# A change to a kernel

A Trainium2 kernel in raw Bass. Each change is traced through the code before it is run; then its result is given, and at the end why.

## The inputs

From the reference program:

~~~python
kernel_name = 'mk_vit_tower_d1_tok_img768_r4_48a25b'
~~~

The reference program's inputs, by name, type and shape:

~~~text
x: float32 [64, 3, 96, 96]
L0_tok_conv_w: float32 [192, 3, 16, 16]
L0_tok_conv_b: float32 [192]
L0_tok_pos_table: float32 [1024, 192]
L0_attn_Wq: float32 [192, 192]
L0_attn_Wk: float32 [192, 192]
L0_attn_bk: float32 [192]
L0_attn_Wv: float32 [192, 192]
L0_attn_bv: float32 [192]
L0_attn_gq: float32 [192]
L0_attn_gk: float32 [192]
L0_attn_Wo: float32 [192, 192]
L0_attn_bo: float32 [192]
L0_ffn_Ws: float32 [192, 9]
L0_ffn_bs: float32 [9]
L0_ffn_W1: float32 [9, 192, 768]
L0_ffn_b1: float32 [9, 768]
L0_ffn_W2: float32 [9, 768, 192]
L0_ffn_b2: float32 [9, 192]
~~~

## The kernel

This version passes the check below. Parts that the changes do not touch are left out, as marked.

~~~python
from contextlib import ExitStack
import concourse.bass as bass
from concourse import mybir
F32 = mybir.dt.float32
I32 = mybir.dt.int32
ALU = mybir.AluOpType
ACT = mybir.ActivationFunctionType
AX = mybir.AxisListType
P = 128
IMAGES, CHANNELS, SIDE = 64, 3, 96
PATCH = 16
GRID = SIDE // PATCH
SEQ = GRID * GRID
TOKENS = IMAGES * SEQ
TILES = TOKENS // P
D = 192
DB = D - P
# ... lines 18 to 27 stand in the diff
EXPERTS = 9
EPS = 1e-5
GROUPS = (TOKENS + (EXPERTS - 1) * (P - 1)) // P
AHEAD = 10
EARLY_ROWS = 4
ROW = D + 2
STEP_IMAGES = 2
ROW_PARTS = ((0, 2), (2, 8), (8, TILES))
STEPS = IMAGES // STEP_IMAGES
BASES_FIRST = 12
PAIR_STEPS = STEPS // 2
SPREAD_LAG, SCORE_LAG, WEIGH_LAG = 6, 7, 8
MIXER_START = TILES + 2
PATCH_END = WEIGH_LAG + PAIR_STEPS
STEP_TOKENS = STEP_IMAGES * SEQ
K3 = TRIPLE * SEQ
TE = TILES * EXPERTS
POS_TABLE_SIDE = 32
# ... lines 46 to 59 stand in the diff
    with ExitStack() as ctx:
        def sb(name, cols, dt=F32):
            return ctx.enter_context(nc.sbuf_tensor(name, [P, cols], dt))
        def sem(name):
            return ctx.enter_context(nc.semaphore(name))
        bank = [ctx.enter_context(nc.psum_tensor(f"bank{i}", [P, 512], F32)) for i in range(4)]
        score_banks = [ctx.enter_context(nc.psum_tensor(f"score_banks{i}", [P, 2 * 512], F32)) for i in range(2)]
        bank += [score_banks[i // 2][:, i % 2 * 512:i % 2 * 512 + 512] for i in range(4)]
        W1A = sb("W1A", EXPERTS * DFF)
        W1B = sb("W1B", EXPERTS * DFF)
        W2 = sb("W2", EXPERTS * FC * D)
        B2 = sb("B2", EXPERTS * D)
# ... lines 72 to 74 left out
        WO = sb("WO", 2 * D)
        WR = sb("WR", 2 * EXPERTS)
        NEGHALF = sb("NEGHALF", 2)
        LOG = sb("LOG", TE)
# ... lines 79 to 81 left out
        IDS = sb("IDS", TILES, I32)
        SLOT_ROWS = sb("SLOT_ROWS", 2 * GROUPS)
        ID = [sb(f"ID{i}", 1, I32) for i in range(2)]
        GROUP_EXPERT = sb("GROUP_EXPERT", GROUPS, I32)
        def const(name, rows=P):
            a, b = CONSTS[name]
            return CST[0:rows, a:b]
# ... lines 89 to 95 left out
        PT = [cut(KC * P) for _ in range(2)]
        CW = cut(KC * D)
        WQKV = [cut(3 * D) for _ in range(2)]
        XN = [cut(D) for _ in range(2)]
        QKN = [cut(4 * P) for _ in range(2)]
        VST = [cut(D) for _ in range(2)]
        marks[0] = 0
        HT = [cut(DFF) for _ in range(2)]
# ... lines 104 to 111 left out
        RT = cut(8 * TE)
        RINGS = sb("RINGS", 3600)
        def ring(at, n):
            return [RINGS[:, at + i * n:at + (i + 1) * n] for i in range(2)]
        nk, ns = 2 * STEP_IMAGES * K3, STEP_IMAGES * TRIPLES * SEQ
        KR = ring(0, nk)
# ... lines 118 to 121 left out
        XT = [sb(f"XT{i}", 2 * P) for i in range(2)]
        V2 = [sb(f"V2{i}", STEP_IMAGES * D) for i in range(2)]
        VS = [sb(f"VS{i}", STEP_IMAGES * TRIPLES * DB) for i in range(2)]
        NP2 = STEP_IMAGES * TRIPLES
        MX = sb("MX", NP2)
        SM = sb("SM", NP2)
# ... lines 128 to 133 stand in the diff
        MVH = [sb(f"MVH{i}", 2) for i in range(2)]
        MVQK = [sb(f"MVQK{i}", 4) for i in range(2)]
        RSH = [sb(f"RSH{i}", 1) for i in range(2)]
        RSQK = [sb(f"RSQK{i}", 2) for i in range(2)]
        VE = sb("VE", 3)
        CB = sb("CB", D)
        SMALL = sb("SMALL", 16 * TILES)
        SMALLE = sb("SMALLE", 8 * EXPERTS)
        GCMP = sb("GCMP", GROUPS * EXPERTS)
# ... lines 143 to 154 left out
        gains_in = sem("gains_in")
        conv_w_in = sem("conv_w_in")
        qkv_w_in = sem("qkv_w_in")
        mixer_w_in = sem("mixer_w_in")
        expert_w_in = sem("expert_w_in")
        patch_in = [sem(f"patch_in{i}") for i in range(2)]
# ... lines 161 to 166 stand in the diff
        h_stats = sem("h_stats")
        h_aggr = sem("h_aggr")
        h_rstd = sem("h_rstd")
        xn_ready = sem("xn_ready")
        h_plus_xn = sem("h_plus_xn")
# ... lines 172 to 191 left out
        denom = sem("denom")
# ... lines 193 to 239 left out
        def two_by_two(e, step, lags, tiles, after=None, counts=None, start=0, outside=0):
            counts = counts or [tiles] * len(lags)
            last = max(lags)
            end = max(lag + count for lag, count in zip(lags, counts))
            first = max(last + 2, outside)
# ... lines 245 to 255 left out
        def one_by_one(step, lags, tiles, after=None, counts=None, start=0):
# ... lines 257 to 263 left out
        def _(sp):
            def h_rows(t0, t1):
                return slice(t0 * D, t1 * D)
            def load_rows(part):
                t0, t1 = ROW_PARTS[part]
                sp.dma_start(H[:, h_rows(t0, t1)], pos[:, h_rows(t0, t1)]).then_inc(pos_in[part], 16)
            sp.dma_start(PT[0], patches[0]).then_inc(patch_in[0], 16)
            sp.dma_start(CW, conv_w).then_inc(conv_w_in, 16)
            sp.dma_start(CB[:], conv_b).then_inc(pos_in[0], 16)
# ... lines 273 to 280 stand in the diff
                sp.dma_start(PT[par], patches[bass.ds(t, 1)].rearrange("a p n -> (a p) n")).then_inc(patch_in[par], 16)
            def store_v(t, par):
                sp.wait_ge(v_copied, t + 1)
                sp.dma_start(v_dram[bass.ds(t * P, P)], VST[par]).then_inc(v_stored[par], 16)
            def load_up(e):
                cols = bass.ds(e * DFF, DFF)
                sp.dma_start(W1A[:, cols], w1[:, cols]).then_inc(expert_w_in, 16)
                sp.dma_start(W1B[0:DB + 1, cols], w1_rest[:, cols]).then_inc(expert_w_in, 16)
            def load_down(e):
                cols = bass.ds(e * FC * D, FC * D)
                sp.dma_start(W2[:, cols], w2[:, cols]).then_inc(expert_w_in, 16)
            def v2_load(p, i, k):
                sp.wait_ge(v_stored[0], 16 * (i + (k + 2) // 2 + 1))
                sp.wait_ge(v_stored[1], 16 * (i + (k + 1) // 2 + 1))
                for par in range(2):
                    a = 2 * p + par
                    if k >= 1:
                        sp.wait_ge(vs_ready, a - 1)
                    for copy in range(TRIPLE):
                        sp.dma_start(V2[par][copy * SEQ:copy * SEQ + SEQ, :].rearrange("p (n d) -> p n d", n=STEP_IMAGES),
                                     v_by_image[:, bass.ds(a * STEP_IMAGES, STEP_IMAGES), :]).then_inc(v2_in[par], 16)
            def load_step(i, ks):
# ... lines 303 to 311 stand in the diff
                    t, par, half = tile_at(i, kp)
                    load_patch(t, par)
                if kv is not None:
                    t, par, half = tile_at(i, kv)
                    store_v(t, par)
# ... lines 317 to 321 left out
            two_by_two(sp, load_step, (0, 4, SPREAD_LAG + 2, TILES - EXPERTS), TILES,
                       counts=(TILES, TILES, PAIR_STEPS, EXPERTS))
            sp.dma_start(B2[:], b2).then_inc(expert_w_in, 16)
            def store_base(t):
                sp.wait_ge(base_ready, t + 1)
                sp.dma_start(out[t * P:t * P + P], BASE[t % 4]).then_inc(out_stored[t % 4], 16)
            for t in range(BASES_FIRST):
                store_base(t)
            sp.wait_ge(scattered, 16 * TILES)
            for r in range(2):
                sp.dma_start(XF[r], packed[r * P:r * P + P]).then_inc(xr_in[r], 16)
            sp.dma_start(SLOT_ROWS[:, :].rearrange("p (g w) -> p g w", w=2),
# ... lines 334 to 336 left out
            def load_group(i, ks):
                n, par, half = tile_at(i, ks[0])
                sp.wait_ge(ffn_t_done, n - 1)
                sp.dma_start(XF[par], packed[bass.ds(n * P, P)]).then_inc(xr_in[par], 16)
            two_by_two(sp, load_group, (0,), GROUPS, start=2)
            for ring4 in range(4):
                sp.wait_ge(out_stored[ring4], 16 * len(range(ring4, TILES, 4)))
            for par in range(2):
                sp.wait_ge(y_added[par], 16 * len(range(par, GROUPS, 2)))
        @block.tensor
        def _(pe):
            ident = const("ident")
            def conv(i, k):
# ... lines 350 to 353 left out
                for c in range(KC):
                    last = pe.matmul(bank[0][:, 0:D], PT[par][:, c * P:c * P + P], CW[:, c * D:c * D + D],
                                     start=c == 0, stop=c == KC - 1)
                last.then_inc(conv_done, 1)
            def transpose_tile(src, dst):
                pe.transpose(dst[:, 0:P], src[:, 0:P], ident)
                return pe.transpose(dst[0:DB, P:2 * P], src[:, P:D], ident)
# ... lines 361 to 365 left out
                if k >= 3:
                    pe.wait_ge(qkT_copied, t - 2)
                transpose_tile(XN[par], bank[1]).then_inc(xt_transposed, 1)
            weighed, projected = [0], [0]
            def project(i, k):
# ... lines 371 to 377 stand in the diff
                x = XT[par]
                pe.matmul(bank[2][:, 0:2 * D], x[:, 0:P], WQKV[0][:, 0:2 * D], start=True, stop=False)
                pe.matmul(bank[2][:, 0:2 * D], x[0:DB + 1, P:2 * P], WQKV[1][0:DB + 1, 0:2 * D], start=False, stop=True).then_inc(qk_done, 1)
                if k >= 1:
                    pe.wait_ge(v_copied, t)
                if weighed[0]:
                    pe.wait_ge(o_copied, weighed[0])
                pe.matmul(bank[3][:, 0:D], x[:, 0:P], WQKV[0][:, 2 * D:3 * D], start=True, stop=False)
                pe.matmul(bank[3][:, 0:D], x[0:DB + 1, P:2 * P], WQKV[1][0:DB + 1, 2 * D:3 * D], start=False, stop=True).then_inc(v_done, 1)
                projected[0] = t + 1
            def transpose_qk(i, k):
# ... lines 389 to 391 left out
                for j in range(4):
                    last = pe.transpose(bank[1][:, j * P:j * P + P], QKN[par][:, j * P:j * P + P], ident)
                last.then_inc(qkT_done, 1)
            def scores(p, par, k):
# ... lines 396 to 399 left out
                for c in range(2):
                    for n in range(STEP_IMAGES):
                        m, to = c * STEP_IMAGES + n, (n * 2 + c) * SEQ
                        for b in range(2):
                            rows = slice(b * DB, b * DB + TW)
                            queries = QK[rows, c * TOKENS + a * STEP_TOKENS + n * SEQ:c * TOKENS + a * STEP_TOKENS + (n + 1) * SEQ]
                            last = pe.matmul(score_banks[par][0:K3, b * 512 + to:b * 512 + to + SEQ],
                                             KR[par][rows, m * K3:(m + 1) * K3], queries, start=True, stop=True)
                last.then_inc(scores_done, 1)
            def weigh_v(p, par):
                a = 2 * p + par
                pe.wait_ge(vs_ready, a + 1)
                pe.wait_ge(v_copied, projected[0])
                if a >= 1:
                    pe.wait_ge(o_copied, a)
                weighed[0] = a + 1
                for c in range(2):
                    for n in range(STEP_IMAGES):
                        for b in range(2):
                            at = (n * TRIPLES + 2 * c + b) * DB
                            m = b * 2 * STEP_IMAGES + n * 2 + c
                            col = D + c * STEP_TOKENS + n * SEQ
                            last = pe.matmul(bank[3][b * DB:b * DB + DB, col:col + SEQ], VS[par][0:K3, at:at + DB],
                                             PR[par][0:K3, m * SEQ:(m + 1) * SEQ], start=True, stop=True)
                last.then_inc(pv_done, 1)
            def patch_step(i, ks):
                kc, kq, kp, kx, k_scores, k_weigh = ks
# ... lines 427 to 430 left out
                if k_weigh is not None:
                    weigh_v(tile_at(i, k_weigh)[0], 0)
                if kq is not None:
                    transpose_qk(i, kq)
                if k_scores is not None:
# ... lines 436 to 450 stand in the diff
                    pe.wait_ge(h2_added, t)
                o = OR[par]
                pe.matmul(bank[0][:, 0:D], o[0:OROWS, 0:P], WO[0:OROWS, 0:D], start=True, stop=False)
                pe.matmul(bank[0][:, 0:D], o[0:OROWS + 1, P:2 * P], WO[0:OROWS + 1, D:2 * D], start=False, stop=True).then_inc(w_done, 1)
            def ffn_up(n, x, first, rest, guard):
                for c in range(FC):
# ... lines 457 to 460 left out
                    last = pe.matmul(bank[3 + g][:, at:at + P], rest[0:DB + 1, c * P:c * P + P], x[0:DB + 1, P:2 * P],
                                     start=False, stop=True)
                    if c % (FC // 2) == FC // 2 - 1:
                        last.then_inc(f1_done, 1)
            def ffn_down(n, par, expert, guard):
                if guard:
                    pe.wait_ge(y_used, n - 1)
                for c in range(FC):
                    if c % (FC // 2) == 0:
                        pe.wait_ge(gelu_done, 2 * n + 1 + c // (FC // 2))
                    last = pe.matmul(bank[6 + par][:, 0:D], HT[par][:, c * P:c * P + P], W2[:, bass.ds((expert * FC + c) * D, D)],
                                     start=c == 0, stop=c == FC - 1)
                last.then_inc(y_done, 1)
            def route(t, par, guard):
# ... lines 475 to 479 left out
                pe.matmul(bank[2][:, 0:EXPERTS], x[:, 0:P], WR[:, 0:EXPERTS], start=True, stop=False)
                pe.matmul(bank[2][:, 0:EXPERTS], x[0:DB + 1, P:2 * P], WR[0:DB + 1, EXPERTS:2 * EXPERTS],
# ... lines 482 to 488 left out
            def mixer_step(i, ks):
                kw, k1, kr, kf, kh = ks
                if kf is not None:
                    t, par, half = tile_at(i, kf)
                    if kf == 0:
                        pe.wait_ge(v_copied, TILES)
                        pe.wait_ge(expert_w_in, 16 * (3 * EXPERTS + 1))
# ... lines 496 to 519 left out
            def count_ranks(s):
                if s == TILES + 1:
                    pe.wait_ge(chosen, 1)
                    onehot = RT[:, 0:TE]
                    pe.wait_ge(h2_added, TILES)
                    pe.matmul(bank[0][:, 0:TE], const("before"), onehot, start=True, stop=True)
                    pe.matmul(bank[2][:, 0:TE], const("ones"), onehot, start=True, stop=True).then_inc(ranks_done, 1)
            mixer_lags = (0, 1, 2, AHEAD, AHEAD + 1)
            def mixer_beside(s):
                if s >= MIXER_START:
                    mixer_step(0, stages(s - MIXER_START, mixer_lags, [TILES] * 5))
                if s == PATCH_END - 1:
                    weigh_v(PAIR_STEPS - 1, 1)
            pe.sem_inc(qkT_done, 2)
            pe.wait_ge(conv_w_in, 16)
            one_by_one(patch_step, (0, 4, 2, 1, SCORE_LAG, WEIGH_LAG), TILES,
                       counts=(TILES,) * 4 + (PAIR_STEPS,) * 2, after=mixer_beside)
            two_by_two(pe, mixer_step, mixer_lags, TILES, count_ranks, start=PATCH_END - MIXER_START)
            def group_step(i, ks):
# ... lines 539 to 546 left out
                if kh is not None:
                    n, par, half = tile_at(i, kh)
                    expert = pe.value_load(GROUP_EXPERT[0:1, bass.ds(n, 1)], min_val=0, max_val=EXPERTS - 1)
                    ffn_down(TILES + n, par, expert, True)
            pe.wait_ge(groups_ready, 1)
            pe.wait_ge(set_up, 6)
            two_by_two(pe, group_step, (0, 1, 2), GROUPS)
        @block.scalar
        def _(act):
            def copy_xt(dst, src):
                act.activation(dst[:, 0:P], src[:, 0:P], ACT.Copy)
                return act.activation(dst[0:DB, P:2 * P], src[0:DB, P:2 * P], ACT.Copy)
            def exp_scores(p, par, k):
                a = 2 * p + par
                act.wait_ge(s_shifted, a + 1)
                if k >= 1:
                    act.wait_ge(pv_done, a - 1)
                act.activation(PR[par][0:K3, :], SB[par][0:K3, :], ACT.Exp, scale=HD ** -0.5).then_inc(exp_done, 1)
            def copy_o(p, par):
                a = 2 * p + par
                act.wait_ge(pv_done, a + 1)
                o = QK[0:OROWS, 0:2 * TOKENS].rearrange("p (c n) -> p c n", c=2)
                act.activation(o[:, :, bass.ds(a * STEP_TOKENS, STEP_TOKENS)],
                               bank[3][0:OROWS, D:D + 2 * STEP_TOKENS].rearrange("p (c n) -> p c n", c=2),
                               ACT.Copy).then_inc(o_copied, 1)
            def patch_step(i, ks):
                kx, kv, kq, k_exp, k_o = ks
                if k_exp is not None:
                    exp_scores(tile_at(i, k_exp)[0], 0, k_exp)
                if k_o is not None:
                    copy_o(tile_at(i, k_o)[0], 0)
                if kq is not None:
                    t, par, half = tile_at(i, kq)
                    act.wait_ge(qkT_done, t + 3)
# ... lines 581 to 594 stand in the diff
                    t, par, half = tile_at(i, kx)
                    act.wait_ge(xt_transposed, t + 1)
                    if kx >= 2:
                        act.wait_ge(v_done, t - 1)
                    copy_xt(XT[par], bank[1]).then_inc(xt_copied, 1)
            def gelu(n, par, guard):
# ... lines 601 to 605 left out
            def mixer_step(i, ks):
                ko, kx, kg = ks
                if kg is not None:
                    t, par, half = tile_at(i, kg)
                    gelu(t, par, kg >= 2)
                if ko is not None:
# ... lines 612 to 618 stand in the diff
                    if ko >= 2:
                        act.wait_ge(w_done, t - 1)
                    o = QK[0:OROWS, 0:2 * TOKENS].rearrange("p (c n) -> p c n", c=2)
                    act.activation(OR[par][0:OROWS, :].rearrange("p (c n) -> p c n", c=2), o[:, :, bass.ds(t * P, P)],
                                   ACT.Copy).then_inc(or_ready, 1)
                if kx is not None:
# ... lines 625 to 630 left out
            def exp_logits(s):
                if s == TILES + 2:
                    act.wait_ge(log_shifted, 1)
                    act.activation(RT[:, 3 * TE:4 * TE], RT[:, 2 * TE:3 * TE], ACT.Exp).then_inc(log_exp, 1)
# ... lines 635 to 638 left out
            two_by_two(act, patch_step, (1, 2, 4, SCORE_LAG, WEIGH_LAG), TILES,
                       counts=(TILES,) * 3 + (PAIR_STEPS,) * 2, after=mixer_beside)
# ... lines 641 to 655 left out
            two_by_two(act, group_step, (0, 1), GROUPS)
        @block.vector
        def _(dve):
            def norm(dst, src, mv, rstd):
                return dve.tensor_scalar(dst, src, mv[:, 0:1], rstd, ALU.subtract, ALU.mult)
            for par in range(2):
# ... lines 662 to 668 stand in the diff
                    p = tile_at(i, k_share)[0]
                    a = 2 * p + d
                    dve.wait_ge(exp_done, a + 1)
                    dve.reduce_sum(SM[0:K3, :], PR[d][0:K3, :].rearrange("p (m q) -> p m q", q=SEQ), axis=AX.X).then_inc(denom, 1)
                if k_max is not None:
                    b = 2 * tile_at(i, k_max)[0] + m
                    dve.wait_ge(scores_done, b + 1)
                    scored = score_banks[m][0:K3, :].rearrange("p (b n) -> p b n", b=2)[:, :, 0:ns // 2]
                    scored = scored.rearrange("p b (m q) -> p b m q", q=SEQ)
                    top = MX[0:K3, :].rearrange("p (b m) -> p b m", b=2)
                    dve.reduce_max(top, scored, axis=AX.X).then_inc(max_ready, 1)
                if k_share is not None:
                    dve.wait_ge(denom, 3 * a + 1)
                    dve.reciprocal(RC[0:K3, :], SM[0:K3, :]).then_inc(denom, 1)
                if k_max is not None:
                    dve.wait_ge(max_ready, b + 1)
                    dve.tensor_tensor(SB[m][0:K3, :].rearrange("p (b m q) -> p b m q", b=2, q=SEQ), scored,
                                      top.unsqueeze(3).to_broadcast([K3, 2, NP2 // 2, SEQ]), ALU.subtract).then_inc(s_shifted, 1)
                if k_share is not None:
# ... lines 688 to 697 stand in the diff
                    t, par, half = tile_at(i, kn)
                    dve.wait_ge(h_rstd, t + 1)
                    if kn >= 2:
                        dve.wait_ge(xt_transposed, t - 1)
                        dve.wait_ge(h_plus_xn, t - 1)
                    norm(XN[par], H[:, bass.ds(t * D, D)], MVH[par], RSH[par][:, 0:1]).then_inc(xn_ready, 1)
                if kq is not None:
                    t, par, half = tile_at(i, kq)
                    dve.wait_ge(qk_rstd, t + 1)
                    dve.wait_ge(qkT_done, t + 1)
                    for j in range(2):
                        padded = QKN[par][:, 2 * j * P:2 * (j + 1) * P].rearrange("p (t w) -> p t w", t=TRIPLES)[:, :, 0:TW]
                        last = norm(padded, bank[2][:, j * D:j * D + D].rearrange("p (t w) -> p t w", t=TRIPLES),
                                    MVQK[par][:, 2 * j:2 * j + 2], RSQK[par][:, j:j + 1])
# ... lines 712 to 720 stand in the diff
                if kh is not None:
                    t, par, half = tile_at(i, kh)
                    if kh in (2, 4, 6, 8):
                        dve.wait_ge(h_set, t // 2 + 1)
                    elif kh == 10:
# ... lines 726 to 728 left out
                    dve.tensor_tensor(h, bank[0][:, 0:D], h, ALU.add).then_inc(h_added, 1)
# ... lines 730 to 736 left out
                if ks_ is not None:
                    t, par, half = tile_at(i, ks_)
                    dve.wait_ge(qk_done, t + 1)
                    for j in range(2):
                        last = dve.bn_stats(STQK[:, 6 * j:6 * j + 6], bank[2][:, j * D:j * D + D])
                    last.then_inc(qk_stats, 1)
                    dve.wait_ge(qk_stats, t + 1)
                    ride(dve)
                    for j in range(2):
                        last = dve.bn_aggr(MVQK[par][:, 2 * j:2 * j + 2], STQK[:, 6 * j:6 * j + 6])
                    last.then_inc(qk_aggr, 1)
            def mixer_step(i, ks):
                kw, kl, kh = ks
                if kw == PATCH_END - MIXER_START:
                    dve.wait_ge(o_copied, STEPS)
                    for par in range(2):
                        dve.memset(XTF[par][DB:DB + 1, P:2 * P], 1.0).then_inc(set_up, 1)
                if kw is not None:
# ... lines 755 to 757 left out
                    dve.tensor_copy(XN2T[DB:DB + 1, bass.ds(t * 2 * P + P, P)], const("ones")[DB:DB + 1])
                    dve.wait_ge(w_done, t + 1)
                    h = H[:, bass.ds(t * D, D)]
                    dve.tensor_tensor(h, bank[0][:, 0:D], h, ALU.add).then_inc(h2_added, 1)
# ... lines 762 to 767 left out
                if kl is not None:
                    t, par, half = tile_at(i, kl)
                    dve.wait_ge(router_done, t + 1)
                    dve.tensor_copy(LOG[:, bass.ds(t * EXPERTS, EXPERTS)], bank[2][:, 0:EXPERTS]).then_inc(log_copied, 1)
# ... lines 772 to 784 left out
                if kh is not None:
                    t, par, half = tile_at(i, kh)
                    dve.wait_ge(y_done, t + 1)
                    dve.tensor_tensor(COMMON[:, :, bass.ds(t * (D // 2), D // 2)],
                                      bank[6 + par][:, 0:D].rearrange("p (g n) -> p g n", g=2),
                                      B2[:, 0:D].rearrange("p (g n) -> p g n", g=2), ALU.add).then_inc(y_used, 1)
# ... lines 791 to 795 left out
            def te(n):
                return RT[:, n * TE:n * TE + TE]
            def by_tile(ap):
                return ap.rearrange("p (t e) -> p t e", e=EXPERTS)
            def by_expert(ap):
                return ap.rearrange("p (e t) -> p e t", t=TILES)
            def over_e(ap):
                return ap.unsqueeze(2).to_broadcast([P, TILES, EXPERTS])
            def over_t(ap):
                return ap.unsqueeze(1).to_broadcast([P, TILES, EXPERTS])
            def small(n):
                return SMALL[:, n * TILES:n * TILES + TILES]
            def per_e(n):
                return SMALLE[:, n * EXPERTS:n * EXPERTS + EXPERTS]
            onehot, scratch, shifted, exped = te(0), te(1), te(2), te(3)
            top, total, prob, inverse, is0, keep, pick = (small(n) for n in range(7))
            counts, running, before = te(4), te(5), te(6)
            def choose():
                dve.wait_ge(log_copied, TILES)
                then(dve.reduce_max(top, by_tile(LOG[:, :]), axis=AX.X))
                dve.tensor_tensor(by_tile(shifted), by_tile(LOG[:, :]), over_e(top), ALU.subtract).then_inc(log_shifted, 1)
                then(dve.tensor_tensor(by_tile(scratch), by_tile(LOG[:, :]), over_e(top), ALU.is_equal))
                then(dve.tensor_tensor(by_tile(scratch), by_tile(scratch), over_t(const("first")), ALU.mult))
                then(dve.reduce_max(pick, by_tile(scratch), axis=AX.X))
                dve.tensor_tensor(by_tile(onehot), over_t(const("first")), over_e(pick), ALU.is_equal).then_inc(chosen, 1)
            def shares():
                dve.wait_ge(log_exp, 1)
                then(dve.reduce_sum(total, by_tile(exped), axis=AX.X))
# ... lines 824 to 826 left out
                then(dve.tensor_tensor(inverse, prob, inverse, ALU.mult))
                then(dve.tensor_scalar(keep, prob, -1.0, 1.0, ALU.mult, ALU.add))
                then(dve.tensor_tensor(inverse, inverse, keep, ALU.subtract))
                then(dve.tensor_tensor(inverse, inverse, is0, ALU.mult))
                then(dve.tensor_tensor(KEEP1[:, :], keep, inverse, ALU.add))
                then(dve.tensor_tensor(inverse, prob, is0, ALU.mult))
                then(dve.tensor_tensor(SHARE[:, :], prob, inverse, ALU.subtract))
                dve.wait_ge(xn2_saved, TILES)
                for place, t0, t1 in ((XN2_EARLY, 0, EARLY_ROWS), (XN2_LATE, EARLY_ROWS, TILES)):
                    rows = place.rearrange("p (t w) -> p t w", w=ROW)
                    dve.tensor_copy(rows[:, :, D], SHARE[:, t0:t1])
                    last = dve.tensor_copy(rows[:, :, D + 1].bitcast(I32), IDS[:, t0:t1])
                last.then_inc(rows_tagged, 1)
            def slots():
                dve.wait_ge(ranks_done, 1)
                then(dve.tensor_copy(by_expert(counts), bank[2][:, 0:TE].rearrange("p (t e) -> p e t", e=EXPERTS)))
                then(dve.tensor_tensor_scan(running, const("keep"), counts, 0.0, ALU.mult, ALU.add))
                then(dve.tensor_tensor(before, running, counts, ALU.subtract))
                then(dve.tensor_tensor(by_expert(scratch), by_expert(running)[:, :, TILES - 1].unsqueeze(2).to_broadcast([P, EXPERTS, TILES]),
                                       const("thresholds").unsqueeze(1).to_broadcast([P, EXPERTS, TILES]), ALU.is_gt))
                then(dve.reduce_sum(per_e(0), by_expert(scratch), axis=AX.X))
                then(dve.memset(per_e(0)[:, 0:1], 0.0))
                then(dve.tensor_tensor_scan(per_e(1), const("ones")[:, 0:EXPERTS], per_e(0), 0.0, ALU.mult, ALU.add))
                then(dve.tensor_tensor(per_e(2), per_e(1), per_e(0), ALU.subtract))
                then(dve.tensor_scalar(per_e(3), per_e(2), float(P), None, ALU.mult))
                then(dve.tensor_tensor(by_expert(before), by_expert(before), per_e(3).unsqueeze(2).to_broadcast([P, EXPERTS, TILES]), ALU.add))
                then(dve.tensor_tensor(by_tile(scratch), bank[0][:, 0:TE].rearrange("p (t e) -> p t e", e=EXPERTS),
                                       before.rearrange("p (e t) -> p t e", t=TILES), ALU.add))
                then(dve.tensor_tensor(scratch, scratch, onehot, ALU.mult))
                then(dve.reduce_sum(top, by_tile(scratch), axis=AX.X))
                then(dve.tensor_scalar(pick, by_tile(onehot)[:, :, 0], float(GROUPS * P), None, ALU.mult))
                then(dve.tensor_tensor(top, top, pick, ALU.add))
                dve.tensor_copy(SLOT[:, :], top).then_inc(slots_ready, 1)
            def group_experts():
                cmp = GCMP[0:1, :].rearrange("p (g e) -> p g e", e=EXPERTS)
                then(dve.tensor_tensor(cmp, per_e(1)[0:1, :].unsqueeze(1).to_broadcast([1, GROUPS, EXPERTS]),
                                       const("groups", 1).unsqueeze(2).to_broadcast([1, GROUPS, EXPERTS]), ALU.is_le))
                then(dve.reduce_sum(SMALL[0:1, 8 * TILES:8 * TILES + GROUPS], cmp, axis=AX.X))
                dve.tensor_scalar(GROUP_EXPERT[0:1, :], SMALL[0:1, 8 * TILES:8 * TILES + GROUPS], float(EXPERTS - 1), None,
                                  ALU.min).then_inc(groups_ready, 1)
            def copy_w1(n, par, guard):
                expert = dve.value_load(GROUP_EXPERT[0:1, bass.ds(n, 1)], min_val=0, max_val=EXPERTS - 1)
# ... lines 869 to 872 left out
                dve.tensor_copy(W1R[par][0:DB + 1, DFF:2 * DFF], W1B[0:DB + 1, cols]).then_inc(w1_copied, 1)
            def base(t):
                if t >= 4:
                    dve.wait_ge(out_stored[t % 4], 16 * (t // 4))
                dve.scalar_tensor_tensor(out=BASE[t % 4].rearrange("p (g n) -> p g n", g=2),
                                         in0=COMMON[:, :, t * (D // 2):(t + 1) * (D // 2)], scalar=KEEP1[:, t:t + 1],
                                         in1=H[:, t * D:t * D + D].rearrange("p (g n) -> p g n", g=2),
                                         op0=ALU.mult, op1=ALU.add).then_inc(base_ready, 1)
# ... lines 881 to 893 left out
            def mixer_beside(s):
                if s == MIXER_START - 1:
                    dve.wait_ge(v_done, TILES)
                    for par in range(2):
                        dve.memset(OR[par][P - 32:P, P:2 * P], 1.0).then_inc(set_up, 1)
                    dve.wait_ge(h_plus_xn, TILES)
                if s >= MIXER_START:
# ... lines 901 to 907 stand in the diff
                if kw is not None:
                    n, par, half = tile_at(i, kw)
                    copy_w1(n, par, True)
                if kh is not None:
                    n, par, half = tile_at(i, kh)
                    expert = dve.value_load(GROUP_EXPERT[0:1, bass.ds(n, 1)], min_val=0, max_val=EXPERTS - 1)
# ... lines 914 to 916 left out
                    dve.tensor_tensor(YR[par], bank[6 + par][:, 0:D], B2[:, bass.ds(expert * D, D)], ALU.add).then_inc(y_used, 1)
# ... lines 918 to 920 left out
                    dve.tensor_scalar(YR[par], YR[par], SLOT_ROWS[:, bass.ds(n * 2, 1)], None, ALU.mult).then_inc(y_scaled, 1)
            two_by_two(dve, group_step, (0, 2), GROUPS, start=2)
        @block.gpsimd
        def _(pool):
            pool.memset(NEGHALF[:, :], -0.5).then_inc(zeroed, 1)
            def add_bias(t0, t1):
                h = H[:, t0 * D:t1 * D].rearrange("p (t d) -> p t d", d=D)
                pool.tensor_tensor(h, h, CB[:, :].unsqueeze(1).to_broadcast([P, t1 - t0, D]), ALU.add).then_inc(h_set, 1)
            pool.wait_ge(pos_in[0], 32)
            add_bias(0, 2)
            def spread(p, par, k):
# ... lines 932 to 934 left out
                for c in range(2):
                    keys = QK[:, bass.ds((2 + c) * TOKENS + a * STEP_TOKENS, STEP_TOKENS)].rearrange("p (n k) -> p n k", k=SEQ)
                    shape = [P, STEP_IMAGES, TRIPLE, SEQ]
                    last = pool.tensor_tensor(KR[par][:, c * nk // 2:(c + 1) * nk // 2].rearrange("p (n h k) -> p n h k", h=TRIPLE, k=SEQ),
                                              keys.unsqueeze(2).to_broadcast(shape),
                                              GM[:, c * TRIPLE:(c + 1) * TRIPLE].unsqueeze(1).unsqueeze(3).to_broadcast(shape), ALU.mult)
                last.then_inc(kr_ready, 1)
            def share(p, par):
                a = 2 * p + par
                pool.wait_ge(denom, 3 * a + 3)
                pool.wait_ge(v2_in[par], 16 * TRIPLE * (p + 1))
                pool.tensor_tensor(VS[par][0:K3, :].rearrange("p (m w) -> p m w", w=DB)[:, :, 0:TW].rearrange("p m (h d) -> p m h d", d=HD),
                                   V2[par][0:K3, :].rearrange("p (m h d) -> p m h d", h=TRIPLE, d=HD),
                                   R2[par][0:K3, :].rearrange("p (m h) -> p m h", h=TRIPLE).unsqueeze(3).to_broadcast([K3, NP2, TRIPLE, HD]),
                                   ALU.mult).then_inc(vs_ready, 1)
# ... lines 950 to 956 left out
            def patch_step(i, ks):
# ... lines 958 to 960 left out
                if kx is not None:
# ... lines 962 to 964 left out
                    pool.tensor_tensor(h, h, XN[par], ALU.add).then_inc(h_plus_xn, 1)
# ... lines 966 to 971 left out
                if kh is not None:
# ... lines 973 to 977 left out
                    pool.tensor_scalar(VE[:, 0:1], MVH[par][:, 1:2], EPS, None, ALU.add).then_inc(ve_h, 1)
# ... lines 979 to 984 left out
                if kq is not None:
# ... lines 986 to 990 left out
                    pool.tensor_scalar(VE[:, 1:3], MVQK[par].rearrange("p (j s) -> p j s", s=2)[:, :, 1], EPS, None, ALU.add).then_inc(ve_qk, 1)
# ... lines 992 to 1001 left out
            def zero_packed():
                zeros = RINGS[:, 4 * DFF - ROW:4 * DFF]
                pool.wait_ge(o_copied, STEPS)
                pool.memset(zeros[:, 0:D + 1], 0.0).then_inc(zeroed, 1)
                pool.memset(zeros[:, D + 1:ROW].bitcast(I32), TOKENS).then_inc(zeroed, 1)
                pool.wait_ge(zeroed, 3)
                pool.dma_start(packed.rearrange("(g p) d -> p g d", p=P),
                               zeros.unsqueeze(1).to_broadcast([P, GROUPS, ROW])).then_inc(packed_zeroed, 16)
            def mixer_step(i, ks):
                kh, = ks
                if kh is not None:
# ... lines 1013 to 1017 left out
                    pool.tensor_scalar(VE[:, 0:1], MVH[par][:, 1:2], EPS, None, ALU.add).then_inc(ve_h, 1)
# ... lines 1019 to 1023 left out
                    rows = xn2_rows(t)[:, 0:D] if isinstance(t, int) else XN2_LATE[:, bass.ds((t - EARLY_ROWS) * ROW, D)]
                    pool.tensor_copy(rows, XR[par]).then_inc(xn2_saved, 1)
# ... lines 1026 to 1029 left out
            two_by_two(pool, patch_step, (0, 2, 1, SPREAD_LAG, SCORE_LAG, WEIGH_LAG), TILES,
                       counts=(TILES,) * 3 + (PAIR_STEPS,) * 3, after=mixer_beside)
# ... lines 1032 to 1036 left out
            for t in range(TILES):
                pool.indirect_dma_start(packed, bass.IndirectOffsetOnAxis(ap=SLOT[:, t:t + 1], axis=0),
                                        xn2_rows(t), None,
                                        bounds_check=GROUPS * P - 1, oob_is_err=False).then_inc(scattered, 16)
            def group_step(i, ks):
# ... lines 1042 to 1051 left out
                pool.indirect_dma_start(out, bass.IndirectOffsetOnAxis(ap=ID[par][:, 0:1], axis=0), YR[par], None,
                                        bounds_check=TOKENS - 1, oob_is_err=False,
                                        compute_op=ALU.add).then_inc(y_added[par], 16)
# ... lines 1055 to 1057 left out
            two_by_two(pool, group_step, (0,), GROUPS)
def _consts(np):
    c = np.zeros((P, NCONST), np.float32)
    def put(name, value):
        a, b = CONSTS[name]
        c[:, a:b] = value
    put("ident", np.eye(P))
    put("before", np.triu(np.ones((P, P)), 1))
    put("ones", 1.0)
    put("first", np.arange(EXPERTS, 0, -1))
    put("thresholds", np.arange(TILES) * P)
# ... lines 1069 to 1076 stand in the diff
    at = np.searchsorted(edges, np.arange(0.0, 1.0 - 1e-06, 1.0 / GRID, dtype=np.float32), side="right")
    return (at[:, None] * POS_TABLE_SIDE + at).reshape(-1)
def kernel(**inputs):
    import numpy as np
    import concourse.bacc as _bacc
    from concourse.bass_utils import run_bass_kernel_spmd as _run
    g = {k: np.asarray(v) for k, v in inputs.items()}
    def with_row(w, b):
        return np.concatenate([w, b[None]], axis=0)
# ... lines 1086 to 1102 stand in the diff
        "conv_w": g["L0_tok_conv_w"].reshape(D, KC, P).transpose(2, 1, 0).reshape(P, KC * D),
# ... lines 1104 to 1111 stand in the diff
        "w2": g["L0_ffn_W2"].reshape(EXPERTS, FC, P, D).transpose(2, 0, 1, 3).reshape(P, EXPERTS * FC * D),
        "b2": np.tile(g["L0_ffn_b2"].reshape(1, -1), (P, 1)),
        "consts": _consts(np),
        "ids": np.arange(TOKENS, dtype=np.int32).reshape(TILES, P).T,
    }
    arrays = {f"in_{k}": np.ascontiguousarray(v) for k, v in arrays.items()}
    nc = _bacc.Bacc("TRN2", target_bir_lowering=False, num_devices=1)
    args = [nc.dram_tensor(k, v.shape, mybir.dt.from_np(v.dtype), kind="ExternalInput").ap() for k, v in arrays.items()]
    out = nc.dram_tensor("out", (TOKENS, D), F32, kind="ExternalOutput").ap()
    vit_kernel(nc, *args, out)
    r = _run(nc, [arrays], core_ids=[0])
    return r.results[0]["out"].reshape(IMAGES, SEQ, D)
~~~

## The check

Each version is built for the chip and then run in the instruction-level simulator with its race detector on. The run must end, and the outputs must be finite and agree with the reference within bounds. A version can fail by a data race, a semaphore race, a deadlock, NaN or inf, wrong values, a read of memory that it has not written, or a refusal by the build. The simulator fills memory that was never written with NaN and refuses most reads of bytes that still belong to an earlier tile. The race detector takes semaphore waits and drains, with what follows from them, as order. Queue order serves between TensorE's matmuls and transposes, except in the row-tile case below; on another engine it does not order a compute instruction's write after an earlier compute instruction's read, whatever the distance. It also counts as data races, when nothing orders them, two engines on one PSUM bank and 32-partition quadrant, reads included; two matmuls from different row tiles of one tiling mode into one bank and quadrant; and two Pool instructions in which different Q7 cores both read or both write the same 16 partitions, the cores being counted from each operand's start partition. A wait on an engine's compute instruction covers its earlier compute instructions. Most reads of SBUF or PSUM bytes last written under another tensor's name are refused, padding included.

## Change 1, to the kernel above

~~~diff
--- before.py
+++ after.py
@@ -18,10 +18,12 @@
 PIXELS = CHANNELS * PATCH * PATCH
 KC = PIXELS // P
 HEADS, HD = 12, 16
+HEADS_A = P // HD
 TRIPLE = 3
 TRIPLES = HEADS // TRIPLE
 TW = TRIPLE * HD
 OROWS = P - HD
+CLEARED = 6
 DFF = 768
 FC = DFF // P
 FH = DFF // 2
@@ -46,14 +48,14 @@
 CONSTS = {}
 _at = 0
 for _name, _n in (("ident", P), ("before", P), ("ones", P), ("first", EXPERTS), ("thresholds", TILES),
-                  ("groups", GROUPS), ("keep", TE), ("heads", TRIPLE),
-                  ("places", TRIPLE)):
+                  ("groups", GROUPS), ("keep", TE), ("heads_a", HEADS_A), ("heads_b", HEADS - HEADS_A),
+                  ("parity", 2)):
     CONSTS[_name] = (_at, _at + _n)
     _at += _n
 NCONST = _at
 def tile_at(i, k):
     return 2 * i + k, k % 2, i + k // 2
-def vit_kernel(nc, patches, conv_w, conv_b, pos, w_qkv, w_o, gains, w_router, w1, w1_rest, w2, b2, consts, ids, out):
+def vit_kernel(nc, patches, conv_w, conv_b, pos, w_qkv, w_o, gq, gk, w_router, w1, w1_rest, w2, b2, consts, ids, out):
     packed = nc.dram_tensor("packed_tokens", (GROUPS * P, ROW), F32, kind="Internal").ap()
     v_dram = nc.dram_tensor("v_rows", (TOKENS, D), F32, kind="Internal").ap()
     v_by_image = v_dram.rearrange("(n k) d -> k n d", k=SEQ)
@@ -128,6 +130,8 @@
         RC = sb("RC", NP2)
         R2 = [sb(f"R2{i}", TRIPLE * NP2) for i in range(2)]
         GAIN = sb("GAIN", 4)
+        HM = sb("HM", TRIPLE)
+        PM = sb("PM", TRIPLE)
         GM = sb("GM", 2 * TRIPLE)
         STH = sb("STH", 6)
         STQK = sb("STQK", 12)
@@ -161,6 +165,7 @@
         gains_ready = sem("gains_ready")
         set_up = sem("set_up")
         cleared = sem("cleared")
+        masks = sem("masks")
         h_set = sem("h_set")
         conv_done = sem("conv_done")
         h_added = sem("h_added")
@@ -273,8 +278,12 @@
             load_rows(0)
             sp.dma_start(PT[1], patches[1]).then_inc(patch_in[1], 16)
             sp.dma_start(CST[:], consts).then_inc(consts_in, 16)
-            sp.dma_start(WQKV[0], w_qkv[0:P]).then_inc(qkv_w_in, 16)
-            sp.dma_start(WQKV[1][0:DB + 1], w_qkv[P:D + 1]).then_inc(qkv_w_in, 16)
+            for rows, n in ((slice(0, P), P), (slice(P, D + 1), DB + 1)):
+                w = WQKV[rows.start // P][0:n]
+                sp.dma_start(w[:, 0:D], w_qkv[rows, 0:D]).then_inc(qkv_w_in, 16)
+                sp.dma_start(w[:, D:D + P], w_qkv[rows, D + DB:2 * D]).then_inc(qkv_w_in, 16)
+                sp.dma_start(w[:, D + P:2 * D], w_qkv[rows, D:D + DB]).then_inc(qkv_w_in, 16)
+                sp.dma_start(w[:, 2 * D:3 * D], w_qkv[rows, 2 * D:3 * D]).then_inc(qkv_w_in, 16)
             load_rows(1)
             def load_patch(t, par):
                 sp.wait_ge(conv_done, t - 1)
@@ -303,9 +312,14 @@
                 kp, kv, k2, ke = ks
                 if kp == 4:
                     load_rows(2)
-                    sp.dma_start(GAIN[:], gains).then_inc(gains_in, 16)
+                    sp.wait_ge(cleared, CLEARED)
+                    for j, g in enumerate((gq, gk)):
+                        halves = g.rearrange("(c b r) o -> b r (c o)", c=2, b=2)
+                        for b in range(2):
+                            sp.dma_start(GAIN[b * DB:b * DB + TW, 2 * j:2 * j + 2], halves[b]).then_inc(gains_in, 16)
                 if kp == 7:
-                    for dst, src in ((WO[:], w_o), (WR[:, 0:EXPERTS], w_router[0:P]), (WR[0:DB + 1, EXPERTS:2 * EXPERTS], w_router[P:D + 1])):
+                    for dst, src in (*((WO[t % 2 * DB:t % 2 * DB + TW, t // 2 * D:t // 2 * D + D], w_o[t * TW:(t + 1) * TW]) for t in range(TRIPLES)),
+                                     (WO[OROWS:OROWS + 1, D:2 * D], w_o[D:D + 1]), (WR[:, 0:EXPERTS], w_router[0:P]), (WR[0:DB + 1, EXPERTS:2 * EXPERTS], w_router[P:D + 1])):
                         sp.dma_start(dst, src).then_inc(mixer_w_in, 16)
                     sp.dma_start(IDS[:], ids).then_inc(mixer_w_in, 16)
                 if kp is not None and kp >= 2:
@@ -371,7 +385,7 @@
                 t, par, half = tile_at(i, k)
                 pe.wait_ge(xt_copied, t + 1)
                 if k == 0:
-                    pe.wait_ge(qkv_w_in, 32)
+                    pe.wait_ge(qkv_w_in, 128)
                     pe.wait_ge(set_up, 2)
                 if k >= 1:
                     pe.wait_ge(qk_normed, t)
@@ -436,15 +450,15 @@
                     scores(tile_at(i, k_scores)[0], 1, k_scores)
                 if kp is not None:
                     project(i, kp)
+                if k_weigh is not None and k_weigh != PAIR_STEPS - 1:
+                    weigh_v(tile_at(i, k_weigh)[0], 1)
                 if kx is not None:
                     transpose_xn(i, kx)
-                if k_weigh is not None and k_weigh != PAIR_STEPS - 1:
-                    weigh_v(tile_at(i, k_weigh)[0], 1)
             def project_o(i, k):
                 t, par, half = tile_at(i, k)
                 pe.wait_ge(or_ready, t + 1)
                 if k == 0:
-                    pe.wait_ge(mixer_w_in, 16 * 4)
+                    pe.wait_ge(mixer_w_in, 16 * 8)
                     pe.wait_ge(set_up, 4)
                     pe.wait_ge(h_added, TILES)
                 if k >= 1:
@@ -581,14 +595,14 @@
                     qk = QK[:, :].rearrange("p (j n) -> p j n", j=4)
                     act.activation(qk[:, :, bass.ds(t * P, P)], bank[1][:, 0:4 * P].rearrange("p (j n) -> p j n", j=4),
                                    ACT.Copy).then_inc(qkT_copied, 1)
+                if k_exp is not None:
+                    exp_scores(tile_at(i, k_exp)[0], 1, k_exp)
                 if kv is not None:
                     t, par, half = tile_at(i, kv)
                     act.wait_ge(v_done, t + 1)
                     if kv >= 2:
                         act.wait_ge(v_stored[par], 16 * half)
                     act.activation(VST[par], bank[3][:, 0:D], ACT.Copy).then_inc(v_copied, 1)
-                if k_exp is not None:
-                    exp_scores(tile_at(i, k_exp)[0], 1, k_exp)
                 if k_o is not None:
                     copy_o(tile_at(i, k_o)[0], 1)
                 if kx is not None:
@@ -612,7 +626,6 @@
                     t, par, half = tile_at(i, ko)
                     if ko == 0:
                         act.wait_ge(v_done, TILES)
-                        act.wait_ge(set_up, 4)
                     if ko <= AHEAD:
                         last = ((t + 1) * P - 1) // STEP_TOKENS
                         act.wait_ge(o_copied, last + 1)
@@ -662,7 +675,9 @@
                 dve.memset(XT[par][DB:DB + 1, P:2 * P], 1.0).then_inc(set_up, 1)
                 dve.memset(QKN[par], 0.0).then_inc(cleared, 1)
                 dve.memset(VS[par][:, :], 0.0).then_inc(cleared, 1)
-            dve.wait_ge(cleared, 4)
+            for t in (GAIN, WO):
+                dve.memset(t[:, :], 0.0).then_inc(cleared, 1)
+            dve.wait_ge(cleared, CLEARED)
             dve.wait_ge(h_set, 1)
             def attention_step(i, m, k_max, d, k_share):
                 if k_share is not None:
@@ -688,10 +703,12 @@
                     dve.wait_ge(denom, 3 * a + 2)
                     if k_share >= 1:
                         dve.wait_ge(vs_ready, a - 1)
+                    if k_share == 0:
+                        dve.wait_ge(masks, 4)
                     shape = [K3, 2, NP2 // 2, TRIPLE]
                     dve.tensor_tensor(R2[d][0:K3, :].rearrange("p (m b h) -> p b m h", b=2, h=TRIPLE),
                                       RC[0:K3, :].rearrange("p (b m) -> p b m", b=2).unsqueeze(3).to_broadcast(shape),
-                                      const("places", K3).unsqueeze(1).unsqueeze(1).to_broadcast(shape), ALU.mult).then_inc(denom, 1)
+                                      PM[0:K3, :].unsqueeze(1).unsqueeze(1).to_broadcast(shape), ALU.mult).then_inc(denom, 1)
             def patch_step(i, ks):
                 kh, kn, ks_, kq, k_max, k_share = ks
                 if kn is not None:
@@ -712,9 +729,15 @@
                     last.then_inc(qk_normed, 1)
                 if kh == 4:
                     dve.wait_ge(consts_in, 16)
-                    dve.wait_ge(gains_in, 16)
+                    dve.wait_ge(gains_in, 64)
+                    heads = const("heads_a")
+                    dve.tensor_tensor(HM[:, :], heads[:, 0:TRIPLE], heads[:, DB // HD:DB // HD + TRIPLE], ALU.add).then_inc(masks, 1)
+                    dve.tensor_copy(PM[0:K3, 0:2], const("parity", K3)).then_inc(masks, 1)
+                    dve.reduce_sum(PM[0:K3, 2:3], const("parity", K3), axis=AX.X).then_inc(masks, 1)
+                    dve.wait_ge(masks, 3)
+                    dve.tensor_scalar(PM[0:K3, 2:3], PM[0:K3, 2:3], -1.0, 1.0, ALU.mult, ALU.add).then_inc(masks, 1)
                     for c in range(2):
-                        last = dve.tensor_scalar(GM[:, c * TRIPLE:(c + 1) * TRIPLE], const("heads"), GAIN[:, c:c + 1],
+                        last = dve.tensor_scalar(GM[:, c * TRIPLE:(c + 1) * TRIPLE], HM[:, :], GAIN[:, c:c + 1],
                                                  GAIN[:, 2 + c:3 + c], ALU.mult, ALU.mult)
                     last.then_inc(gains_ready, 1)
                 attention_step(i, 0, k_max, 1, k_share)
@@ -901,7 +924,7 @@
                     mixer_step(0, stages(s - MIXER_START, mixer_lags, [TILES] * 3))
             two_by_two(dve, patch_step, (0, 1, 2, 3, SCORE_LAG, WEIGH_LAG), TILES,
                        counts=(TILES,) * 4 + (PAIR_STEPS,) * 2, after=mixer_beside)
-            dve.wait_ge(mixer_w_in, 16 * 4)
+            dve.wait_ge(mixer_w_in, 16 * 8)
             two_by_two(dve, mixer_step, mixer_lags, TILES, after_routing, start=PATCH_END - MIXER_START)
             def group_step(i, ks):
                 kw, kh = ks
@@ -1069,8 +1092,9 @@
     put("groups", np.arange(GROUPS))
     put("keep", np.tile(np.arange(TILES) > 0, EXPERTS))
     row = np.arange(P)[:, None]
-    put("heads", row % DB // HD == np.arange(TRIPLE))
-    put("places", row // SEQ == np.arange(TRIPLE))
+    put("heads_a", row // HD == np.arange(HEADS_A))
+    put("heads_b", row // HD == np.arange(HEADS - HEADS_A))
+    put("parity", row // SEQ == np.arange(2))
     return c
 def _position_rows(np):
     edges = np.arange(1.0 / POS_TABLE_SIDE, 1.0, 1.0 / POS_TABLE_SIDE, dtype=np.float32)
@@ -1086,17 +1110,11 @@
     x = g["x"].reshape(IMAGES, CHANNELS, GRID, PATCH, GRID, PATCH).transpose(1, 3, 5, 0, 2, 4)
     x = x.reshape(KC, P, TILES, P).transpose(2, 1, 0, 3).reshape(TILES, P, KC * P)
     zero = np.zeros((D,), np.float32)
-    w_qkv = np.concatenate([with_row(g["L0_attn_Wq"].T, zero), with_row(g["L0_attn_Wk"].T, g["L0_attn_bk"]),
+    w_k = with_row(g["L0_attn_Wk"].T, g["L0_attn_bk"])
+    w_qkv = np.concatenate([with_row(g["L0_attn_Wq"].T, zero), w_k[:, P:D], w_k[:, 0:P],
                             with_row(g["L0_attn_Wv"].T, g["L0_attn_bv"])], axis=1)
     pos = g["L0_tok_pos_table"][_position_rows(np)]
     pos = np.tile(pos, (IMAGES, 1)).reshape(TILES, P, D).transpose(1, 0, 2).reshape(P, TILES * D)
-    def padded(w):
-        out = np.zeros((TRIPLES, DB, w.shape[1]), np.float32)
-        out[:, 0:TW] = w.reshape(TRIPLES, TW, -1)
-        return out.reshape(2, P, -1)
-    w_o = padded(g["L0_attn_Wo"].T)
-    w_o[1, OROWS] = g["L0_attn_bo"]
-    gains = np.concatenate([padded(g[n][:, None])[c] for n in ("L0_attn_gq", "L0_attn_gk") for c in range(2)], axis=1)
     w1 = g["L0_ffn_W1"].transpose(1, 0, 2).reshape(D, EXPERTS * DFF)
     arrays = {
         "patches": x,
@@ -1104,8 +1122,9 @@
         "conv_b": np.tile(g["L0_tok_conv_b"], (P, 1)),
         "pos": pos,
         "w_qkv": w_qkv,
-        "w_o": w_o.transpose(1, 0, 2).reshape(P, 2 * D),
-        "gains": gains,
+        "w_o": with_row(g["L0_attn_Wo"].T, g["L0_attn_bo"]),
+        "gq": g["L0_attn_gq"][:, None],
+        "gk": g["L0_attn_gk"][:, None],
         "w_router": with_row(g["L0_ffn_Ws"], g["L0_ffn_bs"]),
         "w1": w1[0:P],
         "w1_rest": with_row(w1[P:D], g["L0_ffn_b1"].reshape(-1)),
~~~

### Trace

1. The hunks, in order.
   - Constants HEADS_A=8 and CLEARED=6. CONSTS columns `heads_a` (8), `heads_b` (4) and `parity` (2) replace `heads` and `places`.
   - The signature takes `gq`, `gk`. New tensors HM, PM; new semaphore `masks`.
   - SP: WQKV arrives by 8 DMAs; GAIN by 4 DMAs after `cleared`; WO by 5 DMAs.
   - PE: `qkv_w_in` 128, `mixer_w_in` 128, and `weigh_v(…, 1)` moves before `transpose_xn`.
   - ACT: `exp_scores(…, 1)` moves before the `kv` copy to VST; the `set_up` 4 wait goes.
   - DVE: memsets of GAIN and WO, mask building, PM in place of `places`, waits 64 and 128.
   - Host: new constants, K column order, plain w_o, gq, gk.

2. Are the K columns still right? The host lays out Wq, K[128:192], K[0:128], Wv. `w[:, D:D + P]` takes columns D+64 to 2D, which is K[0:128]. `w[:, D + P:2 * D]` takes D to D+64, which is K[128:192]. The device holds Wq, K and V in the old order. Two row blocks by four DMAs is 8, times 16 is 128, equal to the wait.

3. Are the masks equal? HM adds heads_a columns 0:3 and 4:7, so rows 0–47 and 64–111 are marked by head, as `row % 64 // 16` did; rows 48–63 and 112–127 are 0. PM columns 0 and 1 are rows 0–35 and 36–71, and column 2 is 1 minus their sum, which is 1 for rows 72–107. `masks` reaches 3 before the in-place op and before GM reads HM; R2 first reads PM after a wait for 4. The increments come from one engine. These steps close.

4. Do GAIN and WO have writers for every byte? Four old memsets plus two give `cleared` = 6 = CLEARED, and nothing printed blocks the DVE before them. SP waits for 6 at kp 4, ahead of the WO DMAs at kp 7. Blocks t=0..3 land at partition t%2*64, column t//2*192, the old padded layout, and the bias lands in row 112, column D. Counts: GAIN 2×2×16 = 64; mixer 4+1+2+1 = 8, so 128. The GAIN source has a 96-element step in its last dimension; the Trainium skill says this costs one descriptor per element, which is slow yet legal.

5. Does the lost `act.wait_ge(set_up, 4)` let ACT's OR write race the DVE memset of OR rows 96–127? TILES=18, so MIXER_START=20 and the memset sits in the DVE hook at s=19. The ACT hook's own lines are left out; with ko at lag 0 from s=20, as in the PE hook, `exp_scores` in ACT's patch step 20 (k_exp 13, a=26) has waited `s_shifted` for 27. The DVE raises that in its step 20, after the memsets. On that placement the wait covers them.

6. ACT's new order in a step is: exp 0, copy_o 0, qkT copy, exp 1, VST copy, copy_o 1, XT copy. What does exp 1 wait for? `act.wait_ge(s_shifted, a + 1)` and, for k≥1, `act.wait_ge(pv_done, a - 1)`. In step s, k_exp = s−7 and a = 2(s−7)+1, so it waits `pv_done` ≥ 2s−14.

7. Who raises `pv_done` to 2s−14? Each `weigh_v` adds one on its last matmul, in order of a. The count 2s−14 belongs to a = 2s−15 = 2(s−8)+1. With WEIGH_LAG 8, that is `weigh_v(s−8, 1)` in PE step s, the same step.

8. What does that `weigh_v` wait for? `pe.wait_ge(v_copied, projected[0])`. PE runs `project` (lag 2) earlier in step s, which sets projected[0] = (s−2)+1 = s−1. That holds whether the call stands before or after `transpose_xn`. `v_copied` reaches s−1 only with the VST copy of tile s−2, and ACT has kv at lag 2, so it is the copy in ACT step s.

9. First trips by hand.
   - s=7: k_exp=0, so exp 1 has no `pv_done` wait, and PE has no weigh. It passes.
   - s=8: PE runs `weigh_v(0, 0)`; projected[0] is 6 from step 7, and ACT's step 7 copied tile 5, so `v_copied` is 6 and it passes, giving `pv_done` = 1.
   - ACT exp 0 (p=1, a=2) waits `pv_done` ≥ 1, met. copy_o 0 makes `o_copied` 1.
   - PE `project` of tile 6 waits `v_copied` 6 and `o_copied` 1, both met; projected[0] becomes 7. `weigh_v(0, 1)` then waits `v_copied` ≥ 7.
   - ACT exp 1 (p=1, a=3) waits `pv_done` ≥ 2, which only `weigh_v(0, 1)` gives. The copy of tile 6, which would make `v_copied` 7, stands behind it on ACT.

10. Can anything break the ring? The printed lines raise `v_copied` only in the VST copy and `pv_done` only in `weigh_v`. ACT is in-order, and a wait at its head holds the later copy. In the passing code the VST copy came before exp 1, so `v_copied` reached 7 first and the ring was open. Step 8 is below the first looped step, max(8+2, …) = 10, so k_exp is the plain number 1 there and the guarded wait is emitted. A middle step such as s=12 has the same pattern (10 against 10, 11 against 11), though it is never reached.

11. Does the PE move add a cycle of its own? `transpose_xn(s−1)` feeds ACT's last copy in the step and the DVE's `kn` one step later, so nothing that `weigh_v(…, 1)` needs in the printed lines comes from it. The moved PE call alone would close.

12. Weighing: the weights, masks, counts and clears hold. The OR write rests on the `s_shifted` order and is only reached at step 20. The ACT reorder makes PE and ACT wait on each other at step 8, on every schedule and before any output. The forecast is a hang.

Verdict before the run: it deadlocks (chance of passing: 3 in 100).

### Result

The version was refused by the build.

~~~text
ValueError: Your last dimension for in_gq ap.ap=[[1, 48], [96, 2]] isn't contiguous! This results in O(n) DMAs for 1 element each. Fix or silence with `dma_start(..., allow_slow_non_contiguous=True)` or `with nc.allow_non_contiguous_dma(reason=...)`, which add [1, 1] padding
  line 268, in vit_kernel: @block.sync
  line 336, in _: two_by_two(sp, load_step, (0, 4, SPREAD_LAG + 2, TILES - EXPERTS), TILES,
  line 253, in two_by_two: step(0, stages(s, lags, counts))
  line 319, in load_step: sp.dma_start(GAIN[b * DB:b * DB + TW, 2 * j:2 * j + 2], halves[b]).then_inc(gains_in, 16)
~~~

## Trying a fix

The build refuses the source of the `GAIN` DMA. `rearrange("(c b r) o -> b r (c o)", c=2, b=2)` on the 192 by 1 `in_gq` gives `[[1, 48], [96, 2]]`: 48 rows, then two elements 96 apart, since c steps over b times r, 2*48. The change's `halves` lines bring this in; `gk` goes through the same loop. Step 4 saw the stride but took it for legal. A repair needs single-column transfers: block 2*c+b to column 2*j+c, eight DMAs, so the DVE must wait for 128. Allowing slow DMAs would only silence the check. Steps 6 to 9 name a separate fault the refusal hides: exp 1 needs `pv_done` 2 while `weigh_v(0, 1)` needs `v_copied` 7. Restoring ACT's VST copy before exp 1 opens that ring.

~~~diff
--- before.py
+++ after.py
@@ -315,7 +315,7 @@
                     sp.wait_ge(cleared, CLEARED)
                     for j, g in enumerate((gq, gk)):
-                        halves = g.rearrange("(c b r) o -> b r (c o)", c=2, b=2)
-                        for b in range(2):
-                            sp.dma_start(GAIN[b * DB:b * DB + TW, 2 * j:2 * j + 2], halves[b]).then_inc(gains_in, 16)
+                        for n in range(TRIPLES):
+                            b, c = n % 2, n // 2
+                            sp.dma_start(GAIN[b * DB:b * DB + TW, 2 * j + c:2 * j + c + 1], g[n * TW:(n + 1) * TW]).then_inc(gains_in, 16)
                 if kp == 7:
                     for dst, src in (*((WO[t % 2 * DB:t % 2 * DB + TW, t // 2 * D:t // 2 * D + D], w_o[t * TW:(t + 1) * TW]) for t in range(TRIPLES)),
@@ -596,6 +596,4 @@
                     act.activation(qk[:, :, bass.ds(t * P, P)], bank[1][:, 0:4 * P].rearrange("p (j n) -> p j n", j=4),
                                    ACT.Copy).then_inc(qkT_copied, 1)
-                if k_exp is not None:
-                    exp_scores(tile_at(i, k_exp)[0], 1, k_exp)
                 if kv is not None:
                     t, par, half = tile_at(i, kv)
@@ -604,4 +602,6 @@
                         act.wait_ge(v_stored[par], 16 * half)
                     act.activation(VST[par], bank[3][:, 0:D], ACT.Copy).then_inc(v_copied, 1)
+                if k_exp is not None:
+                    exp_scores(tile_at(i, k_exp)[0], 1, k_exp)
                 if k_o is not None:
                     copy_o(tile_at(i, k_o)[0], 1)
@@ -730,5 +730,5 @@
                 if kh == 4:
                     dve.wait_ge(consts_in, 16)
-                    dve.wait_ge(gains_in, 64)
+                    dve.wait_ge(gains_in, 128)
                     heads = const("heads_a")
                     dve.tensor_tensor(HM[:, :], heads[:, 0:TRIPLE], heads[:, DB // HD:DB // HD + TRIPLE], ALU.add).then_inc(masks, 1)
~~~

Each gain source is now 48 rows of one element, and 2*4 DMAs give the 128 that the DVE awaits. The destinations match the old padded layout. With the VST copy first, `v_copied` reaches 7 before exp 1 waits for `pv_done` 2, so the moved PE call can stay. Left-out lines might still wait on old counts or name `heads`, and the dropped `set_up` wait rests on the `s_shifted` order. A pass is likely. Chance of passing: 82 in 100.

The patched version failed with a data race.

~~~text
RaceCondition: Single-core race (core 0)
WRITE(ARENA) without proper synchronization with prior op WRITE(ARENA) which is DVE instruction #320, but this WRITE is only synchronized with DVE instructions through #314.
Prior Instruction I-4118 : DVE Memset wait:S[v_done]>=18 out=[dt.float32@ARENA_set+559624:[[5800, 32], [1, 128]]] mode=Const constant=1065353216  update:S[set_up]++1
Current Instruction I-3180 : ACT Activation wait:S[o_copied]>=2 out=[dt.float32@ARENA_set+2696:[[5800, 112], [1, 256]]] in=[dt.float32@QK_set:[[9216, 112], [2304, 2], [1, 128]], 0, 1, 0] func=ActivationFunctionType.Copy  update:S[or_ready]++1
~~~

### A second try, on top of the first

The refusal is gone, no deadlock is reported, and another fault they hid now shows. The DVE memset I-4118 is `OR[0][96:128, P:2 * P]`: its offset 559624 is 96*5800 + 2824, and 2824 is 2696 + 128. ACT's I-3180 writes rows 0 to 111 of `OR[0]` from 2696, so rows 96 to 111 overlap. ACT is ordered only behind DVE #314, and the memset is #320. `o_copied` 2 and `v_done` 18 do not cover it. Step 5's `s_shifted` argument placed `ko` 0 at step 20; ACT's hook is left out and likely runs it earlier. The change dropped `act.wait_ge(set_up, 4)`, which counted both OR memsets after the two for `XT`. A repair has to order ACT behind them; restoring that one wait does so directly.

~~~diff
--- before.py
+++ after.py
@@ -627,4 +627,5 @@
                     if ko == 0:
                         act.wait_ge(v_done, TILES)
+                        act.wait_ge(set_up, 4)
                     if ko <= AHEAD:
                         last = ((t + 1) * P - 1) // STEP_TOKENS
~~~

`set_up` reaches 4 only after the memsets of `OR[0]` and `OR[1]`, so every later `OR` write on ACT follows them. The DVE memsets wait for `v_done` 18, which ACT also awaits, and the passing kernel had the same wait, so no new ring is expected. The later increments to 6 follow the counted ones on the DVE. The moved PE call, the masks and the left-out lines remain the risk. Chance of passing: 88 in 100.

The patched version passed the check.

The run confirms that the patched version passes; it was not run on a chip. The patch cures the refusal for the check and orders ACT's `OR` write after the DVE memsets. Single-column transfers are one repair of the refusal and not, as the first try says, a need: the kernel before the change took gains packed on the host and passed. It gives up the ACT reorder and the dropped `set_up` wait, and keeps the PE move. No run tested the ACT hunk alone, so the hang stays a hand trace. That ACT's hook "likely runs it earlier" is a guess at left-out lines.

## Why change 1 failed

The rule that decides the first case comes from the message: in raw Bass the builder refuses a DMA whose last dimension is not contiguous (a step above 1 and a count above 1) unless the call or its surroundings allow it. The Trainium skill's DMA page gives the cost behind the rule, one descriptor per element. Before the change the host packed the gains, and one DMA read them without a rearranged view. The patch removes the stride, so it cures the fault for the check. Each source row is still a single element, so the patch meets the builder's rule without joining elements into longer runs.

Two further faults concern order. Engines that each run in program order hang when each holds, behind a wait, the instruction that the other's wait needs; the VST copy before the second `exp_scores` protected the old kernel.

Two engines that write the same bytes need a wait that covers the earlier write. For `OR` rows 96 to 111 that was `act.wait_ge(set_up, 4)`. A wait on `s_shifted` could serve only if it came before ACT's first `OR` write and counted an increment that follows the memsets. The second run shows that no earlier wait of ACT's covered them.

On a chip. The build refuses this version, so no program exists and nothing reaches a chip.

The trace in hindsight. Step 4 found the "96-element step in its last dimension" and called the operand "slow yet legal". A cost was taken as permission, and the builder's own check was not considered, although the printed call carries no allowance.

Step 5 covered the race only "on that placement" of `ko` at step 20, in a hook whose lines are left out. The second run contradicts its conclusion, and step 12 carried the assumption into the weighing. A removed wait whose replacement rests on unprinted lines deserved to count as a risk.

Steps 6 to 10 name a cycle between ACT and PE whose numbers hold, but it was never run: the build stopped first, and both patched versions have the old ACT order. Step 12 ranked this hang first, although a build refusal comes before any execution.

Step 11 puts the DVE's `kn` use of `transpose_xn(s−1)` one step too early. That call raises `xt_transposed` to s, and `dve.wait_ge(xt_transposed, t - 1)` first asks for s at t = s+1, which `kn` with lag 1 reaches in step s+2. The step's conclusion about the PE move does not depend on it.

To carry over. When a change replaces a host-packed array by a rearranged DRAM view, write out the DMA's [step, count] list. In raw Bass, a last dimension with a step above 1 and a count above 1 is refused at build unless the call or a block around it carries the allowance, and that comes before any hang or race. When a change drops a wait, name a printed wait that takes over its order; if the placement is not printed, count the drop as a risk.
